# A change to a kernel

A Trainium2 kernel in raw Bass. Each change is traced through the code before it is run; then its result is given, and at the end why.

## The inputs

From the reference program:

~~~python
kernel_name = 'mk_xattn_ffn_d4_seqx_r8_6f2d93'
~~~

The reference program's inputs, by name, type and shape:

~~~text
x: float32 [1, 1024, 128]
ctx_1024: float32 [1, 6404, 128]
mask_BxSxS2_bf1: bool [1, 1024, 6404]
L0_xattn_Wq: float32 [128, 128]
L0_xattn_bq: float32 [128]
L0_xattn_Wk: float32 [128, 128]
L0_xattn_bk: float32 [128]
L0_xattn_Wv: float32 [128, 128]
L0_xattn_bv: float32 [128]
L0_xattn_Wo: float32 [128, 128]
L0_xattn_bo: float32 [128]
L0_ffn_w_gate: float32 [128, 8]
L0_ffn_c_fc: float32 [8, 128, 384]
L0_ffn_c_proj: float32 [8, 192, 128]
L1_xattn_W_q: float32 [128, 128]
L1_xattn_b_q: float32 [128]
L1_xattn_W_k: float32 [128, 128]
L1_xattn_b_k: float32 [128]
L1_xattn_W_v: float32 [128, 128]
L1_xattn_b_v: float32 [128]
L1_xattn_W_out: float32 [128, 128]
L1_xattn_b_out: float32 [128]
L1_ffn_norm_w: float32 [128]
L1_ffn_router_w: float32 [128, 8]
L1_ffn_w1: float32 [8, 128, 256]
L1_ffn_w3: float32 [8, 128, 256]
L1_ffn_w2: float32 [8, 256, 128]
L2_xattn_Wq: float32 [128, 128]
L2_xattn_Wk: float32 [128, 128]
L2_xattn_Wv: float32 [128, 128]
L2_xattn_Wo: float32 [128, 128]
L2_ffn_router_w: float32 [128, 8]
L2_ffn_router_b: float32 [8]
L2_ffn_expert_up: float32 [8, 512, 128]
L2_ffn_expert_down: float32 [8, 128, 512]
L3_xattn_W_q: float32 [128, 128]
L3_xattn_b_q: float32 [128]
L3_xattn_W_k: float32 [128, 128]
L3_xattn_b_k: float32 [128]
L3_xattn_W_v: float32 [128, 128]
L3_xattn_b_v: float32 [128]
L3_xattn_W_o: float32 [128, 128]
L3_xattn_b_o: float32 [128]
L3_ffn_Wr: float32 [8, 128]
L3_ffn_br: float32 [8]
L3_ffn_Wl1: float32 [8, 128, 512]
L3_ffn_bl1: float32 [8, 512]
L3_ffn_Wl2: float32 [8, 256, 128]
L3_ffn_bl2: float32 [8, 128]
L3_ffn_biases_N: float32 [8]
~~~

## The kernel

This version passes the check below. Parts that the changes do not touch are left out, as marked.

~~~python
import math
from collections import deque, namedtuple
from contextlib import ExitStack
import concourse.bass as bass
from concourse import mybir
ALU = mybir.AluOpType
ACT = mybir.ActivationFunctionType
AX = mybir.AxisListType
F32 = mybir.dt.float32
F16 = mybir.dt.float16
U32 = mybir.dt.uint32
U16 = mybir.dt.uint16
U8 = mybir.dt.uint8
I32 = mybir.dt.int32
P = 128
D = 128
T = 1024
NT = T // P
KEYS = 6404
HEADS, DH = 16, 8
HG = 4
NG = HEADS // HG
ROWS = P // HG
STACK = 3 * DH
QB = 512
QT = QB // P
KT = -(-KEYS // P)
CH = 512
NCH = -(-KEYS // CH)
LAST = KT - 1
LEFT = KEYS - LAST * P
assert 0 < LEFT <= ROWS
EXPS = 2 * LAST + 1
VC = DH + 1
M_ROW = 3 * DH
M_SCALE = 64.0
SCALE = float(DH) ** -0.5
E = 8
CAPACITY = 512
MASKED = 32768.0
M_LEAST = -16384.0
PIECES = QT * HG
RING = 6
HALF_QB = QB // 2
CTX_RING = 2
CTX_FIRST = 8
# ... lines 47 to 53 stand in the diff
HID_RING = 2 * GELUS
ST = 2 * QB // P + E - 1
SLOTS = ST * P
FOURS = [range(i, min(i + 4, ST)) for i in range(0, ST, 4)]
NDIF = 2
KW = KEYS
HALVES = [[(qt, c, 2 * half + j) for c in range(2 * NDIF, NCH) for qt in range(QT) for j in range(2)] for half in range(2)]
BOTH = [[(qt, 2 * i + 1, 2 * half + j) for qt in range(QT) for i in range(NDIF) for j in range(2)] for half in range(2)]
APART = [[(qt, c, 2 * half + j) for c in range(2 * NDIF) for qt in range(QT) for j in range(2)] for half in range(2)]
ITEMS = HALVES[0] + HALVES[1] + BOTH[0] + BOTH[1] + APART[0] + APART[1]
FIRST_BOTH = len(HALVES[0] + HALVES[1])
FIRST_APART = FIRST_BOTH + len(BOTH[0] + BOTH[1])
DIFS_IN = [0 if p in (16, 23, 25) else NDIF for p in range(32)]
DIFS = [(qt, half, i) for qt in range(QT) for i in range(NDIF) for half in range(2)]
SPLITS = [x for c in range(NCH) for x in [(c, False)] + [(c // 2, True)] * (c % 2 and c < 2 * NDIF)]
MASK_N = KEYS * T // P // 2 // PIECES
assert MASK_N * 2 * PIECES * P == KEYS * T and 257 * MASK_N < 1 << 24
K_PIECES = [(a, min(a + 8, LAST)) for a in range(0, LAST, 8)]
PARTS = len(K_PIECES) + NDIF
FFN = [dict(fs=96, nk=2, gated=True, loops=1, alpha=1.0, beta=0.0),
       dict(fs=128, nk=2, gated=True, loops=2, alpha=1e-9, beta=1.0),
       dict(fs=128, nk=4, gated=False, loops=1, alpha=1.0, beta=0.0),
       dict(fs=128, nk=2, gated=True, loops=1, alpha=0.0, beta=1.0)]
def keys_of(kt):
    return min(P, KEYS - kt * P)
def halves_of(kt):
    return (0,) if kt == LAST else (0, 1)
def exp_no(p, kt, half):
    return EXPS * p + 2 * kt + half
def values_of_exp(e):
    return e // EXPS, e % EXPS // 2
def piece_end(i):
    return KEYS if i == len(K_PIECES) - 1 else K_PIECES[i][1] * P
def frees(p, i):
    if i == len(K_PIECES) - 1:
        return p, LAST, 0
    return p, 0 if i >= len(K_PIECES) else K_PIECES[i][1] - 1, 1
def split_of(i):
    return SPLITS.index((i - len(K_PIECES), True) if i >= len(K_PIECES) else (piece_end(i) // CH - (i < len(K_PIECES) - 1), False))
def chunk_of(c):
    return min(CH, KEYS - c * CH)
def chunk(c):
    return slice(c * CH, c * CH + chunk_of(c))
def difference(i):
    return slice(KW + i * CH, KW + i * CH + CH)
def both_of(d):
    qt, half, i = DIFS[d]
    return [ITEMS.index((qt, 2 * i + 1, 2 * half + j)) for j in range(2)]
def is_both(i):
    return FIRST_BOTH <= i < FIRST_APART
def column_of(i):
    c = ITEMS[i][1]
    return c if c >= 2 * NDIF else c // 2 + NDIF * (c % 2)
def difs_of(p):
    return [d for d in range(len(DIFS)) if DIFS[d][2] < DIFS_IN[p]]
def singles_of(p, half):
    n, apart = len(HALVES[0]), FIRST_APART + half * len(APART[0])
    return [i for i in range(apart, apart + len(APART[0])) if ITEMS[i][1] >= 2 * DIFS_IN[p]] + list(range(half * n, half * n + n))
def items_of(p):
    return singles_of(p, 0) + singles_of(p, 1) + [i for d in difs_of(p) for i in both_of(d)]
def dif_before(p, d):
    before = [x for x in difs_of(p) if x < d]
    if before:
        return p, before[-1]
    left = [q for q in range(p) if softmax(phase(q)[0]) and DIFS_IN[q]]
    return (left[-1], difs_of(left[-1])[-1]) if left else None
ITEM_DIF = {i: d for d in range(len(DIFS)) for i in both_of(d)}
def split_behind(c):
    return SPLITS.index((c // 2, True)) if c < 2 * NDIF else SPLITS.index((c, False))
def ctx_ring(l):
    return CTX_RING if l else CTX_FIRST
def split_ring(l):
    return 2 if l else FIRST_SPLITS
def split_slot(l, n):
    return n % split_ring(l)
def tiles_of(c):
    return range(4 * c, min(4 * c + 4, KT))
def softmax(l):
    return l != 2
def unit(u):
# ... lines 134 to 148 left out
def maxima_before(p):
    p -= 1
    while p >= 0 and not softmax(phase(p)[0]):
# ... lines 152 to 179 left out
DMAS = dict(kload=4, ctx=1, win=1, wout=1, scat=4, xload=1, yput=1, yget=4, kput=3, wattn=5, wo=2, wffn=2, out=1, mload=1, krows=4, rest=14, zero=1)
# ... lines 181 to 195 left out
    what, key = s.what, s.key
    if what == "up":
        return not by_dve(*key[:2])
    return what in ("score", "dif") or what == "kv" and key[0] < 3 or what == "qproj" and key[0] in (-2, -1, 0, 1, 2, 5)
# ... lines 200 to 209 left out
class Order:
    def __init__(self, steps):
# ... lines 212 to 217 left out
        for s in steps:
# ... lines 219 to 235 left out
            if in_pairs(s):
                i = ring.pop(0)
                ring.append(i)
# ... lines 239 to 243 left out
            if (s.what, s.key) in held:
                k = held.pop((s.what, s.key))
                idle.append((self.bank[k], (s.what, s.key)))
# ... lines 247 to 251 left out
    def dma_name(self, s):
# ... lines 253 to 258 left out
        if s.what in ("xload", "yget"):
            return f"d_{s.what}{s.key[2]}"
        if s.what in ("win", "wout"):
# ... lines 262 to 268 left out
    def sem(self, what, *key):
        return self.where[what, key][:2] if (what, key) in self.where else (None, 0)
    def before(self, what, *key):
        name, n, k = self.where[what, key]
        return n - k
def kv_steps(l):
    out = []
    for c in range(NCH):
        out.append(Step("SP", "ctx", (l, c)))
        out.append(Step("PE", "kv", (l, c, 0)))
        out.append(Step("DVE", "kc", (l, c)) if l == 3 else Step("ACT", "kc", (l, c)))
        new = [n for n, (i, pair) in enumerate(SPLITS) if (2 * i + 1 if pair else i) == c]
        out += [Step("POOL", "ksplit", (l, n)) for n in new]
        out.append(Step("PE", "kv", (l, c, 1)))
        out.append(Step("DVE", "vc", (l, c)) if l == 3 else Step("ACT", "vc", (l, c)))
# ... lines 284 to 296 left out
def pass_steps(u, lp):
# ... lines 298 to 300 left out
    by = "DVE" if by_dve(u, lp) or l == 3 else "ACT"
# ... lines 302 to 308 left out
    out += [Step("POOL", "scat", (u, lp, c)) for c in range(2)]
# ... lines 310 to 318 left out
    for j in range(ST + n):
        if j < ST:
            if j % 4 == 2 and j // 4 + 1 < len(FOURS):
                out += turned(j // 4 + 1)
            out.append(Step("PE", "up", (u, lp, j)))
            if f["gated"]:
                out += [Step(by, "agc", (u, lp, j)), Step("ACT", "tanh", (u, lp, j))]
            else:
                out.append(Step(by, "upc", (u, lp, j)))
            out += next_fetch()
        if j >= n:
# ... lines 330 to 332 left out
            if k % 4 == 3 or k == ST - 1:
                out.append(Step("SP", "yput", (u, lp, k // 4)))
# ... lines 335 to 340 left out
    out += [Step("POOL", "yget", (u, lp, c)) for c in range(2)]
    out += [Step("DVE", "ysum", (u, lp, c)) for c in range(2)]
    return out
def finish_steps(u):
    l, b = unit(u)
    out = []
    if u >= 0:
# ... lines 348 to 352 left out
        if l == 1:
            out.append(Step("POOL", "zcopy", (u,)))
        for lp in range(FFN[l]["loops"]):
# ... lines 356 to 359 left out
        if l == 1:
            out.append(Step("POOL", "zadd", (u,)))
# ... lines 362 to 365 left out
    else:
        out.append(Step("SP", "out", (b,)))
    return out
def loads(u):
    l, b = unit(u)
    out = []
    if b:
        if l + 2 < 4:
            out += [Step("SP", "wattn", (l + 2,)), Step("DVE", "bqs", (l + 2,))]
        if l + 1 < 4:
            out.append(Step("SP", "wo", (l + 1,)))
        out.append(Step("SP", "wffn", (l,)))
        if l == 3:
            out.append(Step("DVE", "b2s", (l,)))
# ... lines 380 to 382 left out
HOLD = dict(
# ... lines 384 to 389 left out
    POOL=dict(gatea=0.65, gateb=1.45, ksplit=1.82, fill=0.56, zcopy=0.56, var=0.16, rstd=1.0, square=1.0, scale=1.0, center=1.0, win=1.3, wout=1.3,
              scat=5.2, yget=5.2, rexp=0.3),
# ... lines 392 to 396 left out
def steps_before(s):
    w, key = s.what, s.key
# ... lines 399 to 477 left out
    lp = key[1]
# ... lines 479 to 490 left out
    before = pass_before(u, lp)
    if w == "scat":
        return [("slotc", (u, lp))] + ([("xload", (*before, len(FOURS) - 1))] if before else [])
    if w == "xload":
        return [("scat", (u, lp, 1)), ("qadd", (u - 1, NG - 1))] + ([("yput", (*before, len(FOURS) - 1))] if before else [])
# ... lines 496 to 518 left out
    if w == "yget":
        return [("yput", (u, lp, len(FOURS) - 1)), ("slotc", (u, lp))]
    if w == "ysum":
        return [("yget", key), ("routed", (u, lp))] + [("badd", (u, lp))] * (l == 3)
# ... lines 523 to 538 left out
class Plan:
    def __init__(self, units):
        self.before = {}
# ... lines 542 to 544 left out
        self.after = [p + 1 for p in phases if p + 1 < 32 and softmax(phase(p + 1)[0])]
# ... lines 546 to 583 left out
    def next_maxima(self):
        left = [p for p in self.after if self.p is None or p > self.p]
        self.p = left[0] if left else None
        if left:
# ... lines 588 to 590 left out
    def ready(self, s):
        name, t = (s.what, s.key), 0.0
        if name not in self.before:
            self.before[name] = [k for k in steps_before(s) if k in self.todo]
        for k in self.before[name]:
# ... lines 596 to 599 left out
    def event(self, t):
        self.events.append(t)
    def finished(self, s, t):
        self.done[s.what, s.key] = t
        self.out.append(s)
        self.event(t)
        k = s.what, s.key
        if k in self.holds:
# ... lines 608 to 610 left out
            else:
                self.side.append((i, t))
    def engines(self):
        more = True
        while more:
            more = False
            for e in ("ACT", "DVE", "POOL", "SP"):
                while self.free[e] <= self.t:
# ... lines 619 to 668 left out
    def take_bank(self, s):
        if in_pairs(s):
            i = self.ring.pop(0)
            self.ring.append(i)
# ... lines 673 to 721 left out
        if s.what in ("up", "kv", "qproj"):
# ... lines 723 to 731 left out
    def choose(self):
# ... lines 733 to 761 left out
        if dif and (score is None or self.prefer_dif()):
            half = DIFS[dif.key[1]][1]
            start = max(self.start("row", 2 * half + j) for j in range(2))
            if start <= self.t + EPS:
                self.take_bank(dif)
                self.row(dif, (2 * half, 2 * half + 1), start)
                self.heads["ACT"][ATTEND].append(Step("ACT", "relu", dif.key))
                for i in both_of(dif.key[1]):
                    self.both[half].append(i)
# ... lines 771 to 774 left out
        if score:
            left = score.key[1] == LAST
            start = self.start("full") if left else max(self.start("row", 2 * score.key[2] + j) for j in range(2))
            if start <= self.t + EPS:
# ... lines 779 to 781 left out
                if left:
# ... lines 783 to 785 left out
                self.heads["ACT"][ATTEND].append(Step("ACT", "exp", score.key))
# ... lines 787 to 802 left out
        if self.p is not None and len(self.side) > reserved and self.side[0][1] <= self.t and not self.widening:
# ... lines 804 to 814 left out
            if best:
# ... lines 816 to 820 left out
                if free or starving or self.mode == "row" and not av:
                    if start <= self.t + EPS:
# ... lines 823 to 825 left out
                        self.heads["DVE"][ATTEND].append(Step("DVE", "red", s.key))
# ... lines 827 to 857 left out
    def advance(self, left):
        while len(self.scores) > left:
# ... lines 860 to 909 left out
def opening_steps():
    out = []
    def queries(u, at):
# ... lines 913 to 915 left out
        for s in finish_steps(u):
            at += gaps[s.what]
            out.append((at, s))
# ... lines 919 to 922 left out
    for c in range(NCH):
# ... lines 924 to 928 left out
        if c + CTX_FIRST < NCH:
            out.append((at + 1.1, Step("SP", "ctx", (0, c + CTX_FIRST))))
        out += [(at + 2, Step("SP", "kput", (0, n))) for n in new]
        if c % 2 or c == NCH - 1:
            out.append((at + 5, Step("SP", "kload", (0, c // 2))))
        if c % 2 and c < 2 * NDIF:
            out.append((at + 5, Step("SP", "kload", (0, len(K_PIECES) + c // 2))))
# ... lines 936 to 951 left out
    out.sort(key=lambda x: x[0])
# ... lines 953 to 955 left out
        self.engine, self.sem, self.seen = engine, sem, {}
# ... lines 957 to 961 left out
    def __init__(self, engine, sem, n=0):
        self.engine, self.sem, self.n, self.first = engine, sem, n, n
# ... lines 964 to 970 left out
def build(nc, A, out):
    ctx = ExitStack()
    with ctx:
# ... lines 974 to 1071 left out
        names = ["score", "exp", "av", "mx", "red", "bgP", "bgA", "bgV", "bgG",
                 *(f"d_k{i}" for i in range(2 * PARTS)), "d_mask0", "d_mask1", *(f"d_ctx{i}" for i in range(CTX_FIRST)), *(f"d_w{i}" for i in range(W_RING)),
                 *(f"d_xload{i}" for i in range(len(FOURS))), "d_scat", "d_yput", "d_yget0", "d_yget1", "d_zero",
# ... lines 1075 to 1077 left out
        sem = {n: ctx.enter_context(nc.semaphore("s_" + n)) for n in names}
# ... lines 1079 to 1085 left out
        def left(h):
# ... lines 1087 to 1112 left out
        def values(o, l, c):
# ... lines 1114 to 1119 left out
            if c == NCH - 1:
                for h in range(HG):
                    yield (Vleft[l % 2][left(h), :, :].rearrange("p (g h) c -> p g h c", h=HG)[:, :, h, 0:DH],
                           bank[left(h), 3 * P:4 * P].rearrange("p (g h c) -> p g h c", g=NG, h=HG)[:, :, h, :])
# ... lines 1124 to 1127 left out
        def tensor(o):
# ... lines 1129 to 1139 left out
            for s in o.of("PE"):
# ... lines 1141 to 1308 left out
                elif s.what == "kv":
# ... lines 1310 to 1315 left out
                    else:
# ... lines 1317 to 1320 left out
                        if c == NCH - 1:
                            for h in range(HG):
                                last = pe.matmul(bank[left(h), 3 * P:4 * P], context(l, c)[:, chunk_of(c) - LEFT:chunk_of(c)], Wv[l % 2][:],
                                                 start=True, stop=True)
                    last.then_inc(sem["bgP"], 1)
        def scalar(o):
            own = Waiter(act, sem)
            for s in o.of("ACT"):
# ... lines 1329 to 1339 left out
                elif s.what == "relu":
                    p, d = s.key
                    own.wait_ge(*o.sem("dif", p, d))
                    if dif_before(p, d):
                        q, before = dif_before(p, d)
                        for i in both_of(before):
# ... lines 1346 to 1418 left out
        def vector(o):
            own = Waiter(dve, sem)
            full = [P, QT, E]
            for s in o.of("DVE"):
# ... lines 1423 to 1445 left out
                elif s.what == "mflag":
                    before = o.before("mflag")
                    own.wait_ge(*o.sem("msum", PIECES - 1))
                    dve.tensor_reduce(mflag[:, 0:1], msum[:], AX.X, ALU.min).then_inc(sem["bgV"], 1)
                    dve.wait_ge(sem["bgV"], before + 1)
# ... lines 1451 to 1499 left out
                elif s.what == "routea":
                    u, lp = s.key
                    l = unit(u)[0]
                    v = Chain(dve, sem["bgV"], o.before("routea", u, lp))
# ... lines 1504 to 1524 left out
                elif s.what == "routef":
                    v = Chain(dve, sem["bgV"], o.before("routef", *s.key))
# ... lines 1527 to 1529 left out
                elif s.what == "routeg":
                    v = Chain(dve, sem["bgV"], o.before("routeg", *s.key))
# ... lines 1532 to 1534 left out
                elif s.what == "routeh":
                    v = Chain(dve, sem["bgV"], o.before("routeh", *s.key))
# ... lines 1537 to 1539 left out
                elif s.what == "routej":
                    v = Chain(dve, sem["bgV"], o.before("routej", *s.key))
# ... lines 1542 to 1544 left out
                elif s.what == "routek":
                    v = Chain(dve, sem["bgV"], o.before("routek", *s.key))
# ... lines 1547 to 1549 left out
                elif s.what == "routel":
                    v = Chain(dve, sem["bgV"], o.before("routel", *s.key))
# ... lines 1552 to 1554 left out
                elif s.what == "routec":
                    v = Chain(dve, sem["bgV"], o.before("routec", *s.key))
# ... lines 1557 to 1561 left out
                elif s.what == "slota":
                    u, lp = s.key
                    v = Chain(dve, sem["bgV"], o.before("slota", u, lp))
# ... lines 1565 to 1573 left out
                elif s.what == "slotb":
                    v = Chain(dve, sem["bgV"], o.before("slotb", *s.key))
# ... lines 1576 to 1580 left out
                elif s.what == "slotc":
                    v = Chain(dve, sem["bgV"], o.before("slotc", *s.key))
# ... lines 1583 to 1589 left out
                elif s.what == "slotd":
                    v = Chain(dve, sem["bgV"], o.before("slotd", *s.key))
# ... lines 1592 to 1597 left out
                elif s.what == "routed":
                    u, lp = s.key
                    l, b = unit(u)
                    v = Chain(dve, sem["bgV"], o.before("routed", u, lp))
# ... lines 1602 to 1639 left out
                elif s.what == "ksplit":
# ... lines 1641 to 1644 left out
                    before = o.before("ksplit", l, n)
                    own.wait_ge(*o.sem("kc", l, 2 * c + 1 if pair else c))
                    if pair:
                        own.wait_ge(*o.sem("ksplit", l, n - 1))
                        dve.tensor_tensor(k, k, kb32[:, 1, :], ALU.subtract).then_inc(sem["bgV"], 1)
                        before += 1
                        dve.wait_ge(sem["bgV"], before)
                    if n >= FIRST_SPLITS:
                        own.wait_ge(*o.sem("kput", l, n - FIRST_SPLITS))
                    dve.tensor_copy(hi, k).then_inc(sem["bgV"], 1)
                    dve.wait_ge(sem["bgV"], before + 1)
                    dve.tensor_tensor(lo, k, hi, ALU.subtract).then_inc(sem["bgV"], 1)
                elif s.what == "kc":
                    l, c = s.key
                    w = chunk_of(c)
                    own.wait_ge(*o.sem("kv", l, c, 0))
                    own.wait_ge(*(o.sem("ksplit", l, split_behind(c - 2)) if c >= 2 else o.sem("ksplit", l - 1, len(SPLITS) - 1)))
                    dve.tensor_scalar(kb32[:, c % 2, 0:w], bank_of(o, "kv", l, c, 0)[:, 0:w], bk[l % 2][:], None, ALU.add).then_inc(sem["bgV"], 1)
                elif s.what == "vc":
                    l, c = s.key
                    own.wait_ge(*o.sem("kv", l, c, 1))
                    for dst, src in values(o, l, c):
                        last = dve.tensor_copy(dst, src)
                    last.then_inc(sem["bgV"], 1)
                elif s.what == "upc":
                    u, lp, j = s.key
                    own.wait_ge(*o.sem("up", u, lp, j))
                    own.wait_ge(*o.sem("down", u, lp, j - HID_RING))
                    dve.tensor_copy(hid[:, j % HID_RING, :], bank_of(o, "up", u, lp, j)).then_inc(sem["bgV"], 1)
                elif s.what == "drain":
                    p, = s.key
                    own.wait_ge(*o.sem("av", p, KT - 1, 1))
                    own.wait_ge(*o.sem("oT", p - 1))
                    dve.tensor_copy(oS[:], AV[:]).then_inc(sem["bgV"], 1)
                elif s.what == "oflipc":
                    own.wait_ge(*o.sem("oflip", *s.key))
                    dve.tensor_copy(xnT[:], bank_of(o, "oflip", *s.key)).then_inc(sem["bgV"], 1)
                elif s.what == "xTc":
                    own.wait_ge(*o.sem("xT", *s.key))
                    dve.tensor_copy(xnT[:], bank_of(o, "xT", *s.key)).then_inc(sem["bgV"], 1)
                elif s.what == "gTc":
                    u, lp, i = s.key
                    n = len(FOURS[i]) * P
                    own.wait_ge(*o.sem("gT", u, lp, i))
                    dve.tensor_copy(xgT[:, 4 * i * P:4 * i * P + n], bank_of(o, "gT", u, lp, i)[:, 0:n]).then_inc(sem["bgV"], 1)
                elif s.what == "qsplit":
                    u, g = s.key
                    l = u // 2 + 1
                    bank = bank_of(o, "qproj", u, g)
                    own.wait_ge(*o.sem("qproj", u, g))
                    own.wait_ge(*o.sem("bqs", l))
                    dve.tensor_scalar(q16[:, g, :], bank, gamma, bq[l % 2][:, 1, g:g + 1], ALU.mult, ALU.add)
                    dve.tensor_scalar(q32[:, g, :], bank, beta, bq[l % 2][:, 0, g:g + 1], ALU.mult, ALU.add).then_inc(sem["bgV"], 1)
                elif s.what == "yc":
                    u, lp, j = s.key
                    own.wait_ge(*o.sem("down", u, lp, j))
                    dve.tensor_copy(xg[:, j, :], bank_of(o, "down", u, lp, j)[:, 0:D]).then_inc(sem["bgV"], 1)
                elif s.what == "ysum":
                    u, lp, c = s.key
                    x = state_of(u)
                    own.wait_ge(*o.sem("yget", u, lp, c))
                    own.wait_ge(*o.sem("routed", u, lp))
                    own.wait_ge(*(o.sem("ysum", u, lp, 0) if c else o.sem("badd", u, lp)))
                    for t in range(QT):
                        i = QT * c + t
                        last = dve.scalar_tensor_tensor(x[:, t, :], y12[:, i, :], w12[:, i:i + 1], x[:, t, :], ALU.mult, ALU.add)
                    last.then_inc(sem["bgV"], 1)
                elif s.what == "badd":
                    u, lp = s.key
                    x = state_of(u)
                    own.wait_ge(*o.sem("bias", u, lp))
                    dve.tensor_tensor(x, x, bank_of(o, "bias", u, lp).rearrange("p (t d) -> p t d", d=D), ALU.add).then_inc(sem["bgV"], 1)
                elif s.what == "bqs":
                    l, = s.key
                    own.wait_ge(*(o.sem("wattn", l) if l > 1 else o.sem("rest", 0)))
                    for j, factor in enumerate((beta, gamma)):
                        dve.tensor_scalar(bq[l % 2][:, j, :], bqr[l % 2][:], factor, None, ALU.mult).then_inc(sem["bgV"], 1)
                elif s.what == "b2s":
                    own.wait_ge(*o.sem("wffn", 3))
                    dve.tensor_scalar(b2d, b2, 2.0, None, ALU.mult).then_inc(sem["bgV"], 1)
        def gpsimd(o):
            own = Waiter(pool, sem)
            full = [P, QT, D]
            under_way = deque()
            def landed_before(name, n):
                if len(under_way) == IN_FLIGHT:
                    own.wait_ge(*under_way.popleft())
                under_way.append((name, n))
            for s in o.of("POOL"):
                if s.what == "fill":
                    p, = s.key
                    l, b, g = phase(p)
                    own.wait_ge(*o.sem("score", p - 3, LAST, 0))
                    own.wait_ge(*o.sem("qadd", unit_of(p) - 2, g))
                    pool.tensor_copy(QP[p % 3][:], Qst[:, g, block(b)]).then_inc(sem["bgG"], 1)
                elif s.what == "bvadd":
                    u, = s.key
                    l = unit(u)[0]
                    own.wait_ge(*o.sem("norm", end_of(u)))
                    own.wait_ge(*o.sem("wo", l))
                    tok = o_tok[:, u % 2, :, :]
                    pool.tensor_tensor(tok, tok, broadcast(bvo[l % 2][:, 0, :].unsqueeze(1), full), ALU.add).then_inc(sem["bgG"], 1)
                elif s.what == "boadd":
                    u, = s.key
                    l, b = unit(u)
                    x = xs[:, tiles(b), :]
                    own.wait_ge(*o.sem("wo", l))
                    pool.tensor_tensor(x, x, broadcast(bvo[l % 2][:, 1, :].unsqueeze(1), full), ALU.add).then_inc(sem["bgG"], 1)
                elif s.what == "center":
                    u, tag = s.key
                    own.wait_ge(*o.sem("mean", u, tag))
                    if u == -1:
                        own.wait_ge(*o.sem("xT", -2, "a"))
                    pool.tensor_tensor(xn[:], xs[:, tiles(u % 2), :], broadcast(stat[:, 3, :].unsqueeze(2), full), ALU.subtract).then_inc(sem["bgG"], 1)
                elif s.what == "square":
                    u, tag = s.key
                    x = zs if tag[0] == "r" else xn
                    if tag == "r0":
                        own.wait_ge(*o.sem("zcopy", u))
                    elif tag == "r1":
                        own.wait_ge(*o.sem("ysum", u, 0, 1))
                    else:
                        own.wait_ge(*o.sem("center", u, tag))
                    pool.tensor_tensor(sq, x[:], x[:], ALU.mult).then_inc(sem["bgG"], 1)
                elif s.what == "var":
                    eps = 1e-6 if s.key[1][0] == "r" else 1e-5
                    own.wait_ge(*o.sem("sumsq", *s.key))
                    pool.tensor_scalar(stat[:, 1, :], stat[:, 0, :], 1.0 / D, eps, ALU.mult, ALU.add).then_inc(sem["bgG"], 1)
                elif s.what == "rstd":
                    own.wait_ge(*o.sem("var", *s.key))
                    pool.tensor_tensor(stat[:, 3, :], stat[:, 1, :], minus_half[:], ALU.pow).then_inc(sem["bgG"], 1)
                elif s.what == "scale":
                    u, tag = s.key
                    x = zs if tag[0] == "r" else xn
                    own.wait_ge(*o.sem("rstd", u, tag))
                    pool.tensor_tensor(xn[:], x[:], broadcast(stat[:, 3, :].unsqueeze(2), full), ALU.mult).then_inc(sem["bgG"], 1)
                elif s.what == "weight":
                    u, tag = s.key
                    own.wait_ge(*o.sem("wffn", 1))
                    own.wait_ge(*o.sem("scale", u, tag))
                    pool.tensor_tensor(xn[:], xn[:], broadcast(normw[:].unsqueeze(1), full), ALU.mult).then_inc(sem["bgG"], 1)
                elif s.what == "zcopy":
                    own.wait_ge(*o.sem("scale", *s.key, "f"))
                    pool.tensor_copy(zs[:], xn[:]).then_inc(sem["bgG"], 1)
                elif s.what == "zadd":
                    u, = s.key
                    x = xs[:, tiles(u % 2), :]
                    own.wait_ge(*o.sem("ysum", u, last_pass(u), 1))
                    pool.tensor_tensor(x, x, zs[:], ALU.add).then_inc(sem["bgG"], 1)
                elif s.what == "scat":
                    u, lp, c = s.key
                    own.wait_ge(*o.sem("slotc", u, lp))
                    own.wait_ge(*(o.sem("weight", u, f"r{lp}") if unit(u)[0] == 1 else o.sem("scale", u, "f")))
                    if pass_before(u, lp):
                        for i in range(len(FOURS)):
                            own.wait_ge(*o.sem("xload", *pass_before(u, lp), i))
                    for t in range(QT):
                        landed_before("d_scat", o.before("scat", u, lp, c) + 16 * (t + 1))
                        to = bass.IndirectOffsetOnAxis(ap=slot[:, QT * c + t:QT * c + t + 1], axis=0)
                        pool.indirect_dma_start(xslot, to, xn[:, t, :], None).then_inc(sem["d_scat"], 16)
                elif s.what in ("win", "wout"):
                    u, lp, j = s.key
                    w, f = o.wslot[s.what, s.key], FFN[unit(u)[0]]
                    n = 4 * f["fs"] + 4 * (unit(u)[0] == 3) if s.what == "win" else f["nk"] * D
                    own.wait_ge(*o.sem("slotd", u, lp))
                    if fetch_before(s.what, s.key):
                        used, k = fetch_before(s.what, s.key)
                        own.wait_ge(*o.sem(used, *k))
                    landed_before(*o.sem(s.what, *s.key))
                    at = bass.IndirectOffsetOnAxis(ap=widx[:, j:j + 1], axis=0)
                    pool.indirect_dma_start(W[:, w, 0:n], None, A[f"{s.what}{unit(u)[0]}"], at).then_inc(sem[f"d_w{w}"], 16)
                elif s.what == "yget":
                    u, lp, c = s.key
                    own.wait_ge(*o.sem("slotc", u, lp))
                    own.wait_ge(*o.sem("yput", u, lp, len(FOURS) - 1))
                    for t in range(QT):
                        landed_before(f"d_yget{c}", o.before("yget", u, lp, c) + 16 * (t + 1))
                        at = bass.IndirectOffsetOnAxis(ap=slot[:, QT * c + t:QT * c + t + 1], axis=0)
                        pool.indirect_dma_start(y12[:, QT * c + t, :], None, yslot, at).then_inc(sem[f"d_yget{c}"], 16)
                elif s.what == "gatea":
                    u, lp, j = s.key
                    fs = FFN[unit(u)[0]]["fs"]
                    a, g = ag[0:fs, j % 2, 0:2 * P], ag[0:fs, j % 2, 2 * P:4 * P]
                    own.wait_ge(*o.sem("agc", u, lp, j))
                    own.wait_ge(*o.sem("tanh", u, lp, j))
                    pool.tensor_tensor(a, a, g, ALU.mult).then_inc(sem["bgG"], 1)
                elif s.what == "gateb":
                    u, lp, j = s.key
                    fs = FFN[unit(u)[0]]["fs"]
                    t = tb[0:fs, j % 2, :]
                    own.wait_ge(*o.sem("tanh", u, lp, j))
                    pool.tensor_scalar(t, t, 1.0, None, ALU.add).then_inc(sem["bgG"], 1)
                    own.wait_ge(*o.sem("down", u, lp, j - H_RING))
                    pool.wait_ge(sem["bgG"], o.before("gateb", u, lp, j) + 1)
                    pool.tensor_tensor(hT[0:fs, j % H_RING, :], t, ag[0:fs, j % 2, 0:2 * P], ALU.mult).then_inc(sem["bgG"], 1)
                elif s.what == "rexp":
                    own.wait_ge(*o.sem("routeh", *s.key))
                    pool.tensor_tensor(t2[:], e_s[:], t1[:], ALU.pow).then_inc(sem["bgG"], 1)
                elif s.what == "qadd":
                    u, g = s.key
                    own.wait_ge(*o.sem("qsplit", u, g))
                    pool.tensor_tensor(Qst[:, g, block(u % 2)], q32[:, g, :], q16[:, g, :], ALU.add).then_inc(sem["bgG"], 1)
                elif s.what == "ksplit":
                    l, n = s.key
                    c, pair = SPLITS[n]
                    hi, lo = halves(l, n)
                    w = CH if pair else chunk_of(c)
                    k = kb32[:, 0 if pair else c % 2, 0:w]
                    before = o.before("ksplit", l, n)
                    own.wait_ge(*o.sem("kc", l, 2 * c + 1 if pair else c))
                    if pair:
                        own.wait_ge(*o.sem("ksplit", l, n - 1))
                        pool.tensor_tensor(k, k, kb32[:, 1, 0:w], ALU.subtract).then_inc(sem["bgG"], 1)
                        before += 1
                        pool.wait_ge(sem["bgG"], before)
                    if l:
                        own.wait_ge(*(o.sem("kput", l, n - 2) if n >= 2 else o.sem("kput", l - 1, len(SPLITS) - 1 - n)))
                    elif n >= FIRST_SPLITS:
                        own.wait_ge(*o.sem("kput", 0, n - FIRST_SPLITS))
                    pool.tensor_copy(hi[:, 0:w], k).then_inc(sem["bgG"], 1)
                    pool.wait_ge(sem["bgG"], before + 1)
                    pool.tensor_tensor(lo[:, 0:w], k, hi[:, 0:w], ALU.subtract).then_inc(sem["bgG"], 1)
        def wattn(l, done, queue=sp):
            for dst, src in ((bqr, "bq"), (bk, "bk"), (Wk, "Wk"), (Wv, "Wv"), (Wq, "Wq")):
                queue.dma_start(dst[l % 2][:], A[f"{src}{l}"]).then_inc(done, 16)
        def wo(l, done):
            sp.dma_start(Wo[l % 2][:], A[f"Wo{l}"]).then_inc(done, 16)
            sp.dma_start(bvo[l % 2][:], A[f"bvo{l}"].partition_broadcast(P)).then_inc(done, 16)
        def sync(o):
            own = Waiter(sp, sem)
            for s in o.of("SP"):
                if s.what == "kload":
                    p, i = s.key
                    l, b, g = phase(p)
                    done = sem[f"d_k{PARTS * (p % 2) + i}"]
                    cols = slice(K_PIECES[i][0] * P, piece_end(i)) if i < len(K_PIECES) else difference(i - len(K_PIECES))
                    last = split_of(i)
                    own.wait_ge(*o.sem("score", *frees(p - 2, i)))
                    own.wait_ge(*o.sem("kput", l, max(last - 1, 0)))
                    own.wait_ge(*o.sem("kput", l, last))
                    for h in range(HG):
                        rows_in = slice(ROWS * h, ROWS * h + STACK)
                        sp.dma_start(K[p % 2][rows_in, cols], kst[l % 2, g, h, :, cols]).then_inc(done, 16)
                        if i == len(K_PIECES) - 1:
                            sp.dma_start(Kleft[p % 2][rows_in, left(h)], kst[l % 2, g, h, :, KEYS - LEFT:KEYS]).then_inc(done, 16)
                elif s.what == "krows":
                    i, = s.key
                    for h in range(HG):
                        sp.dma_start(K[i][ROWS * h + STACK:ROWS * h + ROWS, :], A["krows"]).then_inc(sem["d_krows"], 16)
                elif s.what == "rest":
                    wattn(1, sem["d_rest"])
                    wo(0, sem["d_rest"])
                    for dst, src in ((upper, A["upper"]), (ones, A["ones"])):
                        sp.dma_start(dst[:], src).then_inc(sem["d_rest"], 16)
                    for dst, src in ((iota, A["iota"]), (fours, A["fours"]), (lower, A["lower"]), (tile_no, A["tile_no"])):
                        sp.dma_start(dst[:], src.partition_broadcast(P)).then_inc(sem["d_rest"], 16)
                    sp.dma_start(row_no[:], A["row_no"]).then_inc(sem["d_rest"], 16)
                elif s.what == "mload":
                    i, = s.key
                    if i >= 2:
# ... lines 1905 to 1922 left out
                elif s.what == "xload":
                    u, lp, i = s.key
                    own.wait_ge(*o.sem("scat", u, lp, 1))
# ... lines 1926 to 2140 left out
        def clear_left(i):
            rows = 3 + i * (1 + HG)
            pool.memset(Vleft[i][:], 0.0).then_inc(sem["row"], 1)
            for h in range(HG):
                pool.wait_ge(sem["row"], rows + h)
                pool.memset(Vleft[i][left(h), :, :].rearrange("p (g h) c -> p g h c", h=HG)[:, :, h, DH:VC], 1.0).then_inc(sem["row"], 1)
# ... lines 2147 to 2257 left out
~~~

## The check

Each version is built for the chip and then run in the instruction-level simulator with its race detector on. The run must end, and the outputs must be finite and agree with the reference within bounds. A version can fail by a data race, a semaphore race, a deadlock, NaN or inf, wrong values, a read of memory that it has not written, or a refusal by the build. The simulator fills memory that was never written with NaN and refuses most reads of bytes that still belong to an earlier tile.

## Change 1, to the kernel above

~~~diff
--- before.py
+++ after.py
@@ -47,7 +47,7 @@
 DVE_SPLITS = 4
 FIRST_SPLITS = 4
 W_RING = 6
-IN_FLIGHT = 1
+IN_FLIGHT = 2
 W_LEN = 516
 H_RING = 4
 GELUS = 3
~~~

### Trace

1. The diff has one hunk. `IN_FLIGHT = 1` becomes 2. The name is read in `landed_before`, inside `gpsimd`, which gates the Pool indirect DMAs: `scat` (xn to `xslot`, semaphore `d_scat`), `win`/`wout` (into `W`, semaphores `d_w{w}`) and `yget` (from `yslot` into `y12`, semaphores `d_yget0` and `d_yget1`). No shape, bank, index or added operand changes.

2. The gate is `if len(under_way) == IN_FLIGHT: own.wait_ge(*under_way.popleft())` followed by `under_way.append((name, n))`. At 1, DMA number k waits for DMA k-1, so only one Pool indirect DMA is ever in flight. At 2, DMA k waits for the entry of DMA k-2, and DMA k-1 may be in flight during that wait.

3. First trips of `scat`, c = 0, with `o.before("scat", u, lp, c)` = 0. Trip t = 0: the deque is empty, entry (`d_scat`, 16) is appended, and the DMA is issued. Trip t = 1: length 1 is not 2, entry (`d_scat`, 32) is appended, and the DMA is issued with no wait. Trip t = 2: length 2, so (`d_scat`, 16) is popped and waited for. Outstanding at that moment are two DMAs, each with `.then_inc(sem["d_scat"], 16)`.

4. Can only the first DMA satisfy `d_scat >= 16`? Nothing orders the second behind the first. The Trainium skill's DMA page states that two DMAs through one engine are not ordered in completion, that each of 16 engines posts its own +1, and that two in-flight DMAs on one semaphore can fill each other's count. The count of 16 can therefore be eight from each, or all from t = 1. The wait can be met by different increments. This is the pattern of a semaphore race.

5. A middle trip repeats it. Trip t = 3 pops (`d_scat`, 32) with t = 1 and t = 2 as the latest two, and t = 0 was only nominally shown landed. `scat` c = 1 has before = 64; its t = 0 pops the (`d_scat`, 48) entry while the DMA behind 64 is also pending. All eight scatters share the one name `d_scat`, since `names` holds a single `"d_scat"`.

6. `yget` has a semaphore per c, yet four DMAs for each. At t = 2 of c = 0, the popped entry is the threshold 16 above before of `d_yget0`, while t = 1 is in flight on it as well. The same shared count arises there.

7. `win` and `wout` use `d_w{w}`, one semaphore per weight slot with a single increment each. A slot's reuse waits through `fetch_before` for the step that used the weights. Two fetches in flight on different slots do not share a count, so this path closes.

8. Do consumers lose an order? `xload` waits for `o.sem("scat", u, lp, 1)`, the full total after c = 1, which no subset of increments reaches. `ysum` waits for `o.sem("yget", u, lp, c)`, also the full total of its semaphore. Those waits need every increment, so data read downstream has landed. Values would stay right.

9. Do two scatters in flight collide as data? Each writes rows of `xslot` named by `slot[:, QT * c + t]`. If slots are unique the bytes are disjoint; the lines that compute `slot` are left out. A detector that takes the destination of the call as all of `xslot` would see two unordered writes, which would be a data race at t = 1, before the wait at t = 2. The printed lines do not settle this. The `yget` DMAs write separate `y12[:, QT * c + t, :]` rows and only read `yslot`.

10. Can the gate deadlock? It waits for older entries already issued, with less waiting than previously, so no cycle is added. Descriptor space for two 128-row gathers in place of one is small growth and nothing refuses it at build.

11. Weighing: the certain fault is the wait in `landed_before` on an intermediate value of `d_scat` while two DMAs add to it, on every schedule of the first `scat`. The kernel elsewhere gives separate semaphores where partial waits are used (`d_xload{i}`, `d_w{i}`, `d_ctx{i}`), in keeping with that hazard. A data race on `xslot` is the lesser alternative. The forecast is a semaphore race on `d_scat`.

Verdict before the run: it fails with a semaphore race (chance of passing: 20 in 100).

### Result

The version failed with a semaphore race.

~~~text
SemaphoreRace: Pool (I-57420) waits for semaphore $147 s_d_scat >= 16, which can be met by Pool (I-57414) (incremented it to 16) and also by Pool (I-57417) (incremented it to 32): on hardware the wait may pass after either.
~~~

## Trying a fix

Step 4 found this fault: I-57420 waits for `s_d_scat` >= 16, while I-57414 and I-57417, its first two scatters, may each supply that count. The gate must wait for a total that includes every increment issued on that name; this also mends step 6's `yget`.

~~~diff
--- before.py
+++ after.py
@@ -1729,5 +1729,7 @@
             def landed_before(name, n):
                 if len(under_way) == IN_FLIGHT:
-                    own.wait_ge(*under_way.popleft())
+                    for issued, total in dict(under_way).items():
+                        own.wait_ge(issued, total)
+                    under_way.clear()
                 under_way.append((name, n))
             for s in o.of("POOL"):
~~~

At a full deque `dict` keeps each name's newest total, so the first gate waits for `d_scat` >= 32, counting both scatters, before a third is issued. `IN_FLIGHT` stays 2, and DMAs go in pairs. Only issued DMAs are waited for, so no deadlock is added. The main risk is a data race between two writes to `xslot`, if the detector ignores the row indices; the slots are likely distinct. Chance of passing: 72 in 100.

The patched version passed the check.

The pass confirms that a gate which counts both increments issued closes the race; the patched version was not run on a chip. `IN_FLIGHT` stays 2, but the rolling window goes: each full deque drains, so `win` and `wout`, on separate semaphores, also wait for their newest DMA. Separate semaphores for the DMAs in flight would serve too. "Likely distinct" is a guess at left-out lines.

## Why change 1 failed

The rule is in the message and in the Trainium skill's DMA page: completions are unordered, and a wait on a semaphore shared by DMAs in flight can be met by the later one's increments. With `IN_FLIGHT` at 1, each wait counted every increment issued so far on its name, and the next DMA came after that wait.

On a chip the wait would not prove that the first scatter landed, but consumers wait for full totals. The wait only bounds how many are in flight; whether exceeding that bound hurts is not settled.

The trace in hindsight. The trace's forecast was right, and by the right cause; steps 3 and 4 decided it.

Step 5 is right that "t = 0 was only nominally shown landed" at the wait on (`d_scat`, 32) in trip t = 3, and could have said more: three DMAs have then been issued, 48 in all, so any two of them can make 32, which leaves any one of t = 0, 1, 2 unproven.

Step 9 left uniqueness of `slot` to omitted lines. The message names a semaphore race and no data race. The patched version still issues two scatters with no wait between them, and passed, so for such a pair the `xslot` doubt closes as far as the check goes.

To carry over. When more DMAs are allowed in flight, check each wait on a partial count: if two outstanding DMAs increment that semaphore, no wait on it for less than their full total shows that a given one landed.
